# A change to a kernel

A Trainium2 kernel in raw Bass. Each change is traced through the code before it is run; then its result is given, and at the end why.

## The reference

~~~python
import numpy as np
import jax
import jax.numpy as jnp
def _softmax(x, axis=-1):
    return jax.nn.softmax(x, axis=axis)
def _gelu(x):
    return jax.nn.gelu(x, approximate=True)
def _silu(x):
    return jax.nn.silu(x)
def _sigmoid(x):
    return jax.nn.sigmoid(x)
def _layernorm(x, axis=-1, eps=1e-05):
    m = jnp.mean(x, axis=axis, keepdims=True)
    v = jnp.var(x, axis=axis, keepdims=True)
    return (x - m) / jnp.sqrt(v + eps)
def _scatter_add(tgt, idx, src, axis=0):
    return tgt.at[idx].add(src)
def _segment_sum(src, seg, n):
    return jax.ops.segment_sum(src, seg, n)
kernel_name = 'mk_rec_standalone_d1_rec_r8_596371'
def setup_inputs(seed: int=0):
    np.random.seed(seed)
    _w = jnp.asarray
    def _rec_inputs():
        import jax
        import jax.numpy as jnp
        _rk = jax.random.key(seed)
        r_state = -0.000928989 + 1.00043 * jax.random.normal(jax.random.fold_in(_rk, 1), (2048, 256), jnp.float32)
        r_token = jax.random.randint(jax.random.fold_in(_rk, 2), (2048,), 49, 31986, jnp.int32)
        return (r_state, r_token)
    r_state, r_token = _rec_inputs()
    def _L0_rec_setup():
        import jax, jax.numpy as jnp
        import numpy as np
        VOCAB = 4000
        HIDDEN = 256
        NLAYERS = 6
        BATCH = 512
        key = jax.random.key(seed)
        k1, k2, k3, k4 = jax.random.split(key, 4)
        state = jax.random.normal(k1, (BATCH, HIDDEN), dtype=jnp.float32)
        token = jax.random.randint(k2, (BATCH,), 0, VOCAB, dtype=jnp.int32)
        ih = jax.random.normal(k3, (NLAYERS, VOCAB, HIDDEN), dtype=jnp.float32) * 0.02
        hh = jax.random.normal(k4, (NLAYERS, HIDDEN, HIDDEN), dtype=jnp.float32) * 0.02
        return {'state': state, 'token': token, 'ih': ih, 'hh': hh}
    _L0_rec_all = _L0_rec_setup()
    _L0_rec_in = {k: v for k, v in _L0_rec_all.items() if k in ('ih', 'hh')}
    del _L0_rec_all
    return {'r_state': r_state, 'r_token': r_token, 'L0_rec_ih': _L0_rec_in['ih'], 'L0_rec_hh': _L0_rec_in['hh']}
def reference(r_state, r_token, L0_rec_ih, L0_rec_hh):
    import jax
    import jax.numpy as jnp
    def _L0_rec_ref(state, token, ih, hh):
        import jax, jax.numpy as jnp
        import numpy as np
        VOCAB = 4000
        HIDDEN = 256
        NLAYERS = 6
        BATCH = 512
        n_layers = ih.shape[0]
        for i in range(n_layers):
            gate = ih[i][token]
            state = jnp.tanh(state + jnp.matmul(state, hh[i]) * gate)
        return state
    y = _L0_rec_ref(r_state, r_token, L0_rec_ih, L0_rec_hh)
    return y
_drawn_inputs = setup_inputs
def setup_inputs(seed=0):
    import zlib
    import numpy as np
    out = dict(_drawn_inputs(seed))
    spreads = {}
    factors = {'L0_rec_ih': 3.854, 'L0_rec_hh': 3.835}
    for name, (base, spread) in spreads.items():
        noise = np.random.default_rng([zlib.crc32(name.encode()), seed]).standard_normal(out[name].shape)
        drawn = base * np.exp(spread * noise) if base else spread * noise
        out[name] = jnp.asarray(drawn.astype(out[name].dtype))
    for name, factor in factors.items():
        out[name] = (out[name] * factor).astype(out[name].dtype)
    return out
~~~

## The kernel

This version passes the check below.

~~~python
import concourse.bass as bass
from concourse import mybir
from contextlib import ExitStack
def gated_recurrence(nc, token, state_cols, state_rows, weights, gate_rows, out):
    fp32, fp16 = mybir.dt.float32, mybir.dt.float16
    i32, u32 = mybir.dt.int32, mybir.dt.uint32
    ALU = mybir.AluOpType
    ACT = mybir.ActivationFunctionType
    P = 128
    ROWS = token.shape[0]
    LAYERS, _, KC, HID = weights.shape
    VOCAB = gate_rows.shape[0] - (P - 1)
    TILES = ROWS // P
    PAIR = 2
    PAIRS = TILES // PAIR
    LAST = LAYERS - 1
    SPLIT = LAYERS - 1
    order = [(l, q) for l in range(LAYERS) for q in range(PAIRS)]
    at = {lq: i for i, lq in enumerate(order)}
    STEPS = len(order)
    END = STEPS - 1
    DMA_PAIRS = (1, 3, 5, 7)
    LAST_TURN = (LAST - 1, PAIRS - 1)
    TURN_LAG = 3
    HEAD_LAG, HEAD_ROWS_LAG = 3, 1
    REST_LAG, REST_ROWS_LAG = 4, 2
    LAST_ON_DVE = (3, 5, 6, 7)
    WHOLE = 3
    ACT_FILLS = {-1: (4, 6, 9, 11), 0: (13,), 1: (15,)}
    DVE_FILLS = {-1: (3, 5, 7, 8, 10, 12), 0: (14,)}
    GROUPS = ((0, 1), (1, SPLIT))
    SUMS_AT = {0: 0, 2: 1, 3: 2, 4: 3, 5: 4}
    TOTALS_AT = {3: 0, 8: 1}
    HEADS_AT = {3: 0, 9: 1, 17: 2, 25: 3, 33: 4}
    RESTS_AT = {4: 0, 10: 1, 18: 2, 26: 3, 34: 4}
    WARM = 9
    TOP = 14
    STATE_SCALE = float(2 ** 15)
    MANTISSA, BIAS = 23, 127
    INDEX_STEPS, SCALE_STEPS = 3, 4
    LOAD_LAG = 3
    PRODUCTS, TURNED, COPIES = 3, 2, 2
    def by_dma(i):
        return order[i][0] < LAST and order[i][1] in DMA_PAIRS and order[i] != LAST_TURN
    def by_pe(i):
        return order[i][0] < LAST and not by_dma(i)
    def on_pool(i):
        layer, q = order[i]
        return layer > 0 and not (layer == LAST and q in LAST_ON_DVE)
    def pe_turns(i):
        return sum(by_pe(n) for n in range(i + 1))
    def dma_turns(i):
        return sum(by_dma(n) for n in range(i + 1))
    def pool_adds(i):
        return sum(on_pool(n) for n in range(i + 1))
    def vector_adds(i):
        return i + 1 - pool_adds(i)
    def landed(l, q):
        return 16 * (l + 1)
    def cuts(i):
        return [slice(j, j + 1) for j in range(PAIR)] if i == END else [slice(0, PAIR)]
    with ExitStack() as ctx:
        def sb(name, shape, dt):
            return ctx.enter_context(nc.sbuf_tensor(name, shape, dt))
        def ps(name, shape, dt):
            return ctx.enter_context(nc.psum_tensor(name, shape, dt))
        def sem(name):
            return ctx.enter_context(nc.semaphore(name))
        state = sb("state", [P, TILES, HID], fp32)
        first_cols = sb("first_cols", [P, PAIRS, KC, PAIR * P], fp32)
        split_cols = sb("split_cols", [P, PAIRS, 2, PAIR, KC, P], fp16)
        split_rows = sb("split_rows", [P, PAIRS, 2, PAIR, HID], fp16)
        gates = sb("gates", [P, TILES, LAYERS, HID], fp32)
        last_row = sb("last_row", [P, LAYERS * HID], fp32)
        sums = sb("sums", [P, PAIRS, PAIR, HID], fp32)
        w_full = sb("w_full", [P, LAYERS, KC * HID], fp32)
        w_head = sb("w_head", [P, SPLIT, KC * HID], fp16)
        w_rest = sb("w_rest", [P, SPLIT, KC * HID], fp16)
        w_abs = sb("w_abs", [P, KC * HID], fp32)
        w_sum = sb("w_sum", [P, SPLIT], fp32)
        w_total = sb("w_total", [P, SPLIT], fp32)
        w_expo = sb("w_expo", [P, SPLIT], i32)
        w_up = sb("w_up", [P, SPLIT], i32)
        w_down = sb("w_down", [P, SPLIT], i32)
        ones = sb("ones", [P, P], fp32)
        ident = sb("ident", [P, P], fp32)
        tok = sb("tok", [P, TILES], i32)
        wrap = sb("wrap", [P, TILES], fp32)
        tok_wrapped = sb("tok_wrapped", [P, TILES], fp32)
        index = sb("index", [P, TILES], u32)
        limit = sb("limit", [P, 1], i32)
        limit_f = sb("limit_f", [P, 1], fp32)
        products = [ps(f"products{n}", [P, PAIR, HID], fp32) for n in range(PRODUCTS)]
        turned = [ps(f"turned{n}", [P, PAIR, KC, P], fp32) for n in range(TURNED)]
        copies = [ps(f"copies{n}", [P, PAIR, HID], fp32) for n in range(COPIES)]
        spare = ps("spare", [P, PAIR, HID], fp32)
        tok_in = sem("tok_in")
        last_in = sem("last_in")
        w_in = [sem(f"w_in{l}") for l in range(LAYERS)]
        cols_in = [sem(f"cols_in{q}") for q in range(PAIRS)]
        rows_in = [sem(f"rows_in{q}") for q in range(PAIRS)]
        gates_in = [sem(f"gates_in{q}") for q in range(PAIRS)]
        act_filled = sem("act_filled")
        vector_filled = sem("vector_filled")
        ident_zero = sem("ident_zero")
        ident_ready = sem("ident_ready")
        limit_ready = sem("limit_ready")
        ones_ready = sem("ones_ready")
        index_steps = sem("index_steps")
        scale_steps = sem("scale_steps")
        w_sum_ready = sem("w_sum_ready")
        total_ready = sem("total_ready")
        w_head_ready = sem("w_head_ready")
        w_rest_ready = sem("w_rest_ready")
        product_ready = sem("product_ready")
        gated_ready = sem("gated_ready")
        vector_added = sem("vector_added")
        pool_added = sem("pool_added")
        state_ready = sem("state_ready")
        turned_ready = sem("turned_ready")
        turned_in = [sem(f"turned_in{q}") for q in range(PAIRS)]
        copy_ready = sem("copy_ready")
        head_ready = sem("head_ready")
        rest_ready = sem("rest_ready")
        head_rows_ready = sem("head_rows_ready")
        rest_rows_ready = sem("rest_rows_ready")
        stored = sem("stored")
        def pair_rows(t, q):
            return t[:, PAIR * q:PAIR * (q + 1), :]
        def product_bank(i, cut):
            return spare if cut.stop - cut.start < PAIR and cut.start > 0 else products[i % PRODUCTS]
        def turned_bank(i):
            return turned[(pe_turns(i) - 1) % TURNED]
        def copy_bank(i):
            return copies[(dma_turns(i) - 1) % COPIES]
        block = ctx.enter_context(nc.Block())
        @block.sync
        def _(sp):
            def load_cols(q):
                sp.dma_start(first_cols[:, q].rearrange("p c r -> p (c r)"),
                             state_cols[q].rearrange("k c r -> k (c r)")).then_inc(cols_in[q], 16)
            def load_rows(q):
                sp.dma_start(pair_rows(state, q), pair_rows(state_rows, q)).then_inc(rows_in[q], 16)
            def load_weights(l):
                sp.dma_start(w_full[:, l], weights[l].rearrange("p c n -> p (c n)")).then_inc(w_in[l], 16)
            sp.dma_start(tok[:, :], token.rearrange("(p t) -> p t", t=TILES)).then_inc(tok_in, 16)
            sp.dma_start(last_row[:, :], gate_rows[VOCAB - 1:]).then_inc(last_in, 16)
            load_cols(0)
            load_weights(0)
            load_cols(1)
            load_rows(0)
            load_cols(2)
            for i in range(STEPS):
                if i + 3 < PAIRS:
                    sp.wait_ge(product_ready, i + 1)
                    load_cols(i + 3)
                    load_rows(i + 1)
                    load_weights(i + 1)
                elif i + 3 == PAIRS:
                    load_rows(i + 1)
                    load_rows(i + 2)
                if i >= LOAD_LAG and by_dma(i - LOAD_LAG):
                    q = order[i - LOAD_LAG][1]
                    sp.wait_ge(rest_rows_ready, dma_turns(i - LOAD_LAG))
                    sp.dma_start_transpose(split_cols[:, q].rearrange("p s j k r -> p (s j k) r"),
                                           split_rows[:, q].rearrange("p s j n -> p (s j n)")).then_inc(turned_in[q], 16)
            out_v = out.rearrange("(p t) h -> p t h", t=TILES)
            stores = 0
            for i in range(STEPS):
                layer, q = order[i]
                if layer == LAST:
                    for n, cut in enumerate(cuts(i)):
                        stores += 1
                        sp.wait_ge(state_ready, i + 1 + n)
                        sp.dma_start(pair_rows(out_v, q)[:, cut], pair_rows(state, q)[:, cut]).then_inc(stored, 16)
            sp.wait_ge(stored, 16 * stores)
        @block.gpsimd
        def _(pool):
            nc.gpsimd.iota(limit[:, :], pattern=[[0, 1]], base=VOCAB - 1, channel_multiplier=1).then_inc(limit_ready, 1)
            nc.gpsimd.memset(ident[:, :], 0.0).then_inc(ident_zero, 1)
            pool.wait_ge(ident_zero, 1)
            nc.gpsimd.affine_select(out=ident[:, :], in_=ident[:, :], compare_op=ALU.not_equal, fill=1.0,
                                    base=0, pattern=[[-1, P]], channel_multiplier=1).then_inc(ident_ready, 1)
            pool.wait_ge(index_steps, INDEX_STEPS)
            by_act = [t for tiles in ACT_FILLS.values() for t in tiles]
            by_vector = [t for tiles in DVE_FILLS.values() for t in tiles]
            for t in range(TILES):
                offset = bass.IndirectOffsetOnAxis(ap=index[:, t:t + 1], axis=0)
                row = gates[:, t].rearrange("p l h -> p (l h)")
                if t < WHOLE:
                    pool.indirect_dma_start(row, None, gate_rows, offset).then_inc(gates_in[t // PAIR], 16)
                    continue
                if t in by_act:
                    pool.wait_ge(act_filled, by_act.index(t) + 1)
                else:
                    pool.wait_ge(vector_filled, by_vector.index(t) + 1)
                pool.indirect_dma_start(row, None, gate_rows, offset, bounds_check=VOCAB - 1,
                                        oob_is_err=False).then_inc(gates_in[t // PAIR], 16)
            for i in range(STEPS):
                if on_pool(i):
                    q = order[i][1]
                    pool.wait_ge(gated_ready, i + 1)
                    nc.gpsimd.tensor_tensor(sums[:, q], sums[:, q], pair_rows(state, q),
                                            ALU.add).then_inc(pool_added, 1)
        @block.tensor
        def _(pe):
            def first_product(q, j, bank):
                for k in range(KC):
                    last = nc.tensor.matmul(bank[:, j, :], first_cols[:, q, k, j * P:(j + 1) * P],
                                            w_full[:, 0, k * HID:(k + 1) * HID],
                                            start=(k == 0), stop=(k == KC - 1))
                return last
            def split_product(l, q, j, bank):
                terms = [(s, w, k) for k in range(KC) for s, w in ((0, w_head), (0, w_rest), (1, w_head))]
                for n, (s, w, k) in enumerate(terms):
                    last = nc.tensor.matmul(bank[:, j, :], split_cols[:, q, s, j, k, :],
                                            w[:, l - 1, k * HID:(k + 1) * HID],
                                            start=(n == 0), stop=(n == len(terms) - 1))
                return last
            def product(i):
                layer, q = order[i]
                if layer == 0:
                    pe.wait_ge(cols_in[q], 16)
                    if i == 0:
                        pe.wait_ge(w_in[0], 16)
                elif by_dma(at[layer - 1, q]):
                    pe.wait_ge(turned_in[q], landed(layer - 1, q))
                else:
                    pe.wait_ge(rest_ready, pe_turns(at[layer - 1, q]))
                if layer > 0 and q == 0:
                    pe.wait_ge(w_rest_ready, layer)
                if i >= PRODUCTS:
                    pe.wait_ge(gated_ready, i + 1 - PRODUCTS)
                for cut in cuts(i):
                    bank = product_bank(i, cut)
                    for j in range(cut.start, cut.stop):
                        last = first_product(q, j, bank) if layer == 0 else split_product(layer, q, j, bank)
                    last.then_inc(product_ready, 1)
            def turn(i):
                q = order[i][1]
                pe.wait_ge(state_ready, i + 1)
                if pe_turns(i) > TURNED:
                    pe.wait_ge(rest_ready, pe_turns(i) - TURNED)
                for j in range(PAIR):
                    for k in range(KC):
                        last = nc.tensor.transpose(turned_bank(i)[:, j, k, :],
                                                   state[:, PAIR * q + j, k * P:(k + 1) * P], ident[:, :])
                last.then_inc(turned_ready, 1)
            def totals(group):
                lo, hi = GROUPS[group]
                pe.wait_ge(w_sum_ready, hi)
                nc.tensor.matmul(spare[:, 0, lo:hi], ones[:, :], w_sum[:, lo:hi],
                                 start=True, stop=True).then_inc(total_ready, 1)
            pe.wait_ge(ones_ready, 1)
            for _ in range(WARM):
                nc.tensor.matmul(spare[:, 0, 0:P], ones[:, :], ones[:, :], start=True, stop=True)
            pe.wait_ge(ident_ready, 1)
            for i in range(STEPS):
                product(i)
                if i in TOTALS_AT:
                    totals(TOTALS_AT[i])
                if i >= TURN_LAG and by_pe(i - TURN_LAG):
                    turn(i - TURN_LAG)
        @block.scalar
        def _(act):
            def fill(t):
                act.wait_ge(last_in, 16)
                nc.scalar.activation(gates[:, t].rearrange("p l h -> p (l h)"), last_row[:, :],
                                     ACT.Copy).then_inc(act_filled, 1)
            def w_sums(l):
                act.wait_ge(w_in[1 + l], 16)
                if l >= 1:
                    act.wait_ge(w_sum_ready, l)
                nc.scalar.activation(w_abs[:, :], w_full[:, 1 + l, :], ACT.Abs,
                                     accum_out=w_sum[:, l:l + 1]).then_inc(w_sum_ready, 1)
            def w_make_head(l):
                act.wait_ge(scale_steps, (1 if l == 0 else 2) * SCALE_STEPS)
                nc.scalar.activation(w_head[:, l, :], w_full[:, 1 + l, :], ACT.Copy,
                                     scale=w_up[:, :].bitcast(fp32)[:, l:l + 1]).then_inc(w_head_ready, 1)
            def make_head(i):
                q = order[i][1]
                act.wait_ge(turned_ready, pe_turns(i))
                nc.scalar.activation(split_cols[:, q, 0], turned_bank(i)[:, :, :, :], ACT.Copy,
                                     scale=STATE_SCALE).then_inc(head_ready, 1)
            def make_head_rows(i):
                q = order[i][1]
                act.wait_ge(copy_ready, dma_turns(i))
                nc.scalar.activation(split_rows[:, q, 0], copy_bank(i)[:, :, :], ACT.Copy,
                                     scale=STATE_SCALE).then_inc(head_rows_ready, 1)
            def new_state(i):
                q = order[i][1]
                if on_pool(i):
                    act.wait_ge(pool_added, pool_adds(i))
                else:
                    act.wait_ge(vector_added, vector_adds(i))
                for n, cut in enumerate(cuts(i)):
                    if n >= 1:
                        act.wait_ge(vector_added, vector_adds(i) + n)
                    nc.scalar.activation(pair_rows(state, q)[:, cut], sums[:, q, cut], ACT.Tanh).then_inc(state_ready, 1)
                if by_dma(i):
                    if dma_turns(i) > COPIES:
                        act.wait_ge(rest_rows_ready, dma_turns(i) - COPIES)
                    nc.scalar.activation(copy_bank(i)[:, :, :], sums[:, q], ACT.Tanh).then_inc(copy_ready, 1)
            for t in ACT_FILLS[-1]:
                fill(t)
            for i in range(STEPS):
                if i >= HEAD_LAG and by_pe(i - HEAD_LAG):
                    make_head(i - HEAD_LAG)
                if i >= HEAD_ROWS_LAG and by_dma(i - HEAD_ROWS_LAG):
                    make_head_rows(i - HEAD_ROWS_LAG)
                new_state(i)
                for t in ACT_FILLS.get(i, ()):
                    fill(t)
                if i in SUMS_AT:
                    w_sums(SUMS_AT[i])
                if i in HEADS_AT:
                    w_make_head(HEADS_AT[i])
        @block.vector
        def _(dve):
            def fill(t):
                dve.wait_ge(last_in, 16)
                nc.vector.tensor_copy(gates[:, t].rearrange("p l h -> p (l h)"),
                                      last_row[:, :]).then_inc(vector_filled, 1)
            def scales(group):
                lo, hi = GROUPS[group]
                done = group * SCALE_STEPS
                dve.wait_ge(total_ready, group + 1)
                nc.vector.tensor_scalar(w_total[:, lo:hi], spare[:, 0, lo:hi], 2.0 ** -90, None,
                                        ALU.max).then_inc(scale_steps, 1)
                dve.wait_ge(scale_steps, done + 1)
                nc.vector.tensor_scalar(w_expo[:, lo:hi], w_total[:, lo:hi].bitcast(i32), 0x7F800000, None,
                                        ALU.bitwise_and).then_inc(scale_steps, 1)
                dve.wait_ge(scale_steps, done + 2)
                nc.vector.tensor_scalar(w_up[:, lo:hi], w_expo[:, lo:hi], -1.0,
                                        float((2 * BIAS + TOP) << MANTISSA),
                                        ALU.mult, ALU.add).then_inc(scale_steps, 1)
                nc.vector.tensor_scalar(w_down[:, lo:hi], w_expo[:, lo:hi], -float((TOP + 15) << MANTISSA), None,
                                        ALU.add).then_inc(scale_steps, 1)
            def w_make_rest(l):
                dve.wait_ge(w_head_ready, l + 1)
                nc.vector.scalar_tensor_tensor(out=w_rest[:, l, :], in0=w_full[:, 1 + l, :],
                                               scalar=w_up[:, :].bitcast(fp32)[:, l:l + 1], in1=w_head[:, l, :],
                                               op0=ALU.mult, op1=ALU.subtract).then_inc(w_rest_ready, 1)
            def gated(i, n, cut):
                layer, q = order[i]
                dve.wait_ge(product_ready, i + 1 + n)
                if layer == 0:
                    dve.wait_ge(gates_in[q], 16 * PAIR)
                product = product_bank(i, cut)[:, cut]
                g = pair_rows(gates, q)[:, cut, layer, :]
                if layer == 0:
                    nc.vector.tensor_tensor(sums[:, q, cut], product, g, ALU.mult).then_inc(gated_ready, 1)
                else:
                    down = w_down[:, :].bitcast(fp32)[:, layer - 1:layer]
                    nc.vector.scalar_tensor_tensor(out=sums[:, q, cut], in0=product, scalar=down, in1=g,
                                                   op0=ALU.mult, op1=ALU.mult).then_inc(gated_ready, 1)
            def add_state(i, n, cut):
                layer, q = order[i]
                dve.wait_ge(gated_ready, i + 1 + n)
                if layer == 0:
                    dve.wait_ge(rows_in[q], 16)
                nc.vector.tensor_tensor(sums[:, q, cut], sums[:, q, cut], pair_rows(state, q)[:, cut],
                                        ALU.add).then_inc(vector_added, 1)
            def make_rest(i):
                q = order[i][1]
                dve.wait_ge(head_ready, pe_turns(i))
                nc.vector.scalar_tensor_tensor(out=split_cols[:, q, 1], in0=turned_bank(i)[:, :, :, :],
                                               scalar=STATE_SCALE, in1=split_cols[:, q, 0], op0=ALU.mult,
                                               op1=ALU.subtract).then_inc(rest_ready, 1)
            def make_rest_rows(i):
                q = order[i][1]
                dve.wait_ge(head_rows_ready, dma_turns(i))
                nc.vector.scalar_tensor_tensor(out=split_rows[:, q, 1], in0=copy_bank(i)[:, :, :], scalar=STATE_SCALE,
                                               in1=split_rows[:, q, 0], op0=ALU.mult,
                                               op1=ALU.subtract).then_inc(rest_rows_ready, 1)
            nc.vector.memset(ones[:, :], 1.0).then_inc(ones_ready, 1)
            dve.wait_ge(limit_ready, 1)
            nc.vector.tensor_copy(limit_f[:, :], limit[:, :]).then_inc(limit_ready, 1)
            dve.wait_ge(tok_in, 16)
            nc.vector.tensor_scalar(wrap[:, :], tok[:, :], 0.0, float(VOCAB), ALU.is_lt,
                                    ALU.mult).then_inc(index_steps, 1)
            dve.wait_ge(index_steps, 1)
            nc.vector.tensor_tensor(tok_wrapped[:, :], tok[:, :], wrap[:, :], ALU.add).then_inc(index_steps, 1)
            dve.wait_ge(index_steps, 2)
            dve.wait_ge(limit_ready, 2)
            nc.vector.tensor_scalar(index[:, :], tok_wrapped[:, :], 0.0, limit_f[:, 0:1], ALU.max,
                                    ALU.min).then_inc(index_steps, 1)
            for t in DVE_FILLS[-1]:
                fill(t)
            for i in range(STEPS):
                for n, cut in enumerate(cuts(i)):
                    gated(i, n, cut)
                    if n == 0 and i >= REST_LAG and by_pe(i - REST_LAG):
                        make_rest(i - REST_LAG)
                    if n == 0 and i >= REST_ROWS_LAG and by_dma(i - REST_ROWS_LAG):
                        make_rest_rows(i - REST_ROWS_LAG)
                    if not on_pool(i):
                        add_state(i, n, cut)
                for t in DVE_FILLS.get(i, ()):
                    fill(t)
                if i in TOTALS_AT:
                    scales(TOTALS_AT[i])
                if i in RESTS_AT:
                    w_make_rest(RESTS_AT[i])
def kernel(**inputs):
    import numpy as _np
    import concourse.bacc as _bacc
    from concourse import mybir as _mybir
    from concourse.bass_utils import run_bass_kernel_spmd as _run
    state = _np.asarray(inputs["r_state"])
    token = _np.asarray(inputs["r_token"])
    ih = _np.asarray(inputs["L0_rec_ih"])
    hh = _np.asarray(inputs["L0_rec_hh"])
    rows, hid = state.shape
    layers, vocab, _ = ih.shape
    tiles, chunks = rows // 128, hid // 128
    gate_rows = ih.transpose(1, 0, 2).reshape(vocab, layers * hid)
    gate_rows = _np.concatenate([gate_rows, _np.repeat(gate_rows[-1:], 127, axis=0)])
    host = {
        "token": token,
        "state_cols": state.reshape(128, tiles // 2, 2, chunks, 128).transpose(1, 4, 3, 2, 0).reshape(
            tiles // 2, 128, chunks, 256),
        "state_rows": state.reshape(128, tiles, hid),
        "weights": hh.reshape(layers, chunks, 128, hid).transpose(0, 2, 1, 3),
        "gate_rows": gate_rows,
    }
    nc = _bacc.Bacc("TRN2", target_bir_lowering=False, num_devices=1)
    arrays, args = {}, []
    for name, a in host.items():
        a = _np.ascontiguousarray(a)
        arrays[f"in_{name}"] = a
        args.append(nc.dram_tensor(f"in_{name}", a.shape, _mybir.dt.from_np(a.dtype), kind="ExternalInput").ap())
    args.append(nc.dram_tensor("out_0", (rows, hid), _mybir.dt.float32, kind="ExternalOutput").ap())
    gated_recurrence(nc, *args)
    r = _run(nc, [arrays], core_ids=[0])
    return r.results[0]["out_0"]
~~~

## The check

Each version is built for the chip and then run in the instruction-level simulator with its race detector on. The run must end, and the outputs must be finite and agree with the reference within bounds. A version can fail by a data race, a semaphore race, a deadlock, NaN or inf, wrong values, a read of memory that it has not written, or a refusal by the build. The simulator fills memory that was never written with NaN and refuses most reads of bytes that still belong to an earlier tile.

## Change 1, to the kernel above

~~~diff
--- before.py
+++ after.py
@@ -25,9 +25,9 @@
     HEAD_LAG, HEAD_ROWS_LAG = 3, 1
     REST_LAG, REST_ROWS_LAG = 4, 2
     LAST_ON_DVE = (3, 5, 6, 7)
-    WHOLE = 3
-    ACT_FILLS = {-1: (4, 6, 9, 11), 0: (13,), 1: (15,)}
-    DVE_FILLS = {-1: (3, 5, 7, 8, 10, 12), 0: (14,)}
+    WHOLE = 2
+    ACT_FILLS = {-1: (2, 4, 6, 8), 0: (10, 12), 1: (14,)}
+    DVE_FILLS = {-1: (3, 5, 7), 0: (9, 11), 1: (13, 15)}
     GROUPS = ((0, 1), (1, SPLIT))
     SUMS_AT = {0: 0, 2: 1, 3: 2, 4: 3, 5: 4}
     TOTALS_AT = {3: 0, 8: 1}
@@ -71,7 +71,8 @@
         split_cols = sb("split_cols", [P, PAIRS, 2, PAIR, KC, P], fp16)
         split_rows = sb("split_rows", [P, PAIRS, 2, PAIR, HID], fp16)
         gates = sb("gates", [P, TILES, LAYERS, HID], fp32)
-        last_row = sb("last_row", [P, LAYERS * HID], fp32)
+        last_row = sb("last_row", [1, LAYERS * HID], fp32)
+        last_rows = sb("last_rows", [P, LAYERS * HID], fp32)
         sums = sb("sums", [P, PAIRS, PAIR, HID], fp32)
         w_full = sb("w_full", [P, LAYERS, KC * HID], fp32)
         w_head = sb("w_head", [P, SPLIT, KC * HID], fp16)
@@ -91,11 +92,16 @@
         limit = sb("limit", [P, 1], i32)
         limit_f = sb("limit_f", [P, 1], fp32)
         products = [ps(f"products{n}", [P, PAIR, HID], fp32) for n in range(PRODUCTS)]
-        turned = [ps(f"turned{n}", [P, PAIR, KC, P], fp32) for n in range(TURNED)]
-        copies = [ps(f"copies{n}", [P, PAIR, HID], fp32) for n in range(COPIES)]
-        spare = ps("spare", [P, PAIR, HID], fp32)
+        turned0 = ps("turned0", [P, PAIR, KC, P], fp32)
+        copies0 = ps("copies0", [P, PAIR, HID], fp32)
+        later = ps("later", [P, 3, PAIR * HID], fp32)
+        turned = [turned0, later[:, 0, :].rearrange("p (j k r) -> p j k r", j=PAIR, k=KC)]
+        copies = [copies0, later[:, 1, :].rearrange("p (j h) -> p j h", j=PAIR)]
+        spare = later[:, 2, :].rearrange("p (j h) -> p j h", j=PAIR)
         tok_in = sem("tok_in")
         last_in = sem("last_in")
+        spread_ready = sem("spread_ready")
+        last_rows_ready = sem("last_rows_ready")
         w_in = [sem(f"w_in{l}") for l in range(LAYERS)]
         cols_in = [sem(f"cols_in{q}") for q in range(PAIRS)]
         rows_in = [sem(f"rows_in{q}") for q in range(PAIRS)]
@@ -131,8 +137,12 @@
             return spare if cut.stop - cut.start < PAIR and cut.start > 0 else products[i % PRODUCTS]
         def turned_bank(i):
             return turned[(pe_turns(i) - 1) % TURNED]
+        def totals_bank(group):
+            return spare if group > 0 else copies0
         def copy_bank(i):
             return copies[(dma_turns(i) - 1) % COPIES]
+        def all_filled(engine):
+            engine.wait_ge(vector_filled, sum(len(tiles) for tiles in DVE_FILLS.values()))
         block = ctx.enter_context(nc.Block())
         @block.sync
         def _(sp):
@@ -144,7 +154,7 @@
             def load_weights(l):
                 sp.dma_start(w_full[:, l], weights[l].rearrange("p c n -> p (c n)")).then_inc(w_in[l], 16)
             sp.dma_start(tok[:, :], token.rearrange("(p t) -> p t", t=TILES)).then_inc(tok_in, 16)
-            sp.dma_start(last_row[:, :], gate_rows[VOCAB - 1:]).then_inc(last_in, 16)
+            sp.dma_start(last_row[:, :], gate_rows[VOCAB - 1:VOCAB]).then_inc(last_in, 16)
             load_cols(0)
             load_weights(0)
             load_cols(1)
@@ -241,6 +251,8 @@
                 pe.wait_ge(state_ready, i + 1)
                 if pe_turns(i) > TURNED:
                     pe.wait_ge(rest_ready, pe_turns(i) - TURNED)
+                elif pe_turns(i) == TURNED:
+                    all_filled(pe)
                 for j in range(PAIR):
                     for k in range(KC):
                         last = nc.tensor.transpose(turned_bank(i)[:, j, k, :],
@@ -249,11 +261,17 @@
             def totals(group):
                 lo, hi = GROUPS[group]
                 pe.wait_ge(w_sum_ready, hi)
-                nc.tensor.matmul(spare[:, 0, lo:hi], ones[:, :], w_sum[:, lo:hi],
+                if group > 0:
+                    all_filled(pe)
+                nc.tensor.matmul(totals_bank(group)[:, 0, lo:hi], ones[:, :], w_sum[:, lo:hi],
                                  start=True, stop=True).then_inc(total_ready, 1)
             pe.wait_ge(ones_ready, 1)
             for _ in range(WARM):
-                nc.tensor.matmul(spare[:, 0, 0:P], ones[:, :], ones[:, :], start=True, stop=True)
+                nc.tensor.matmul(copies0[:, 0, 0:P], ones[:, :], ones[:, :], start=True, stop=True)
+            pe.wait_ge(last_in, 16)
+            for n in range(3):
+                nc.tensor.matmul(later[:, n, :], ones[0:1, :], last_row[:, n * PAIR * HID:(n + 1) * PAIR * HID],
+                                 start=True, stop=True).then_inc(spread_ready, 1)
             pe.wait_ge(ident_ready, 1)
             for i in range(STEPS):
                 product(i)
@@ -264,8 +282,8 @@
         @block.scalar
         def _(act):
             def fill(t):
-                act.wait_ge(last_in, 16)
-                nc.scalar.activation(gates[:, t].rearrange("p l h -> p (l h)"), last_row[:, :],
+                act.wait_ge(last_rows_ready, 3)
+                nc.scalar.activation(gates[:, t].rearrange("p l h -> p (l h)"), last_rows[:, :],
                                      ACT.Copy).then_inc(act_filled, 1)
             def w_sums(l):
                 act.wait_ge(w_in[1 + l], 16)
@@ -300,6 +318,10 @@
                 if by_dma(i):
                     if dma_turns(i) > COPIES:
                         act.wait_ge(rest_rows_ready, dma_turns(i) - COPIES)
+                    elif dma_turns(i) == COPIES:
+                        all_filled(act)
+                    else:
+                        act.wait_ge(scale_steps, 1)
                     nc.scalar.activation(copy_bank(i)[:, :, :], sums[:, q], ACT.Tanh).then_inc(copy_ready, 1)
             for t in ACT_FILLS[-1]:
                 fill(t)
@@ -318,14 +340,13 @@
         @block.vector
         def _(dve):
             def fill(t):
-                dve.wait_ge(last_in, 16)
                 nc.vector.tensor_copy(gates[:, t].rearrange("p l h -> p (l h)"),
-                                      last_row[:, :]).then_inc(vector_filled, 1)
+                                      later[:, :, :].rearrange("p b n -> p (b n)")).then_inc(vector_filled, 1)
             def scales(group):
                 lo, hi = GROUPS[group]
                 done = group * SCALE_STEPS
                 dve.wait_ge(total_ready, group + 1)
-                nc.vector.tensor_scalar(w_total[:, lo:hi], spare[:, 0, lo:hi], 2.0 ** -90, None,
+                nc.vector.tensor_scalar(w_total[:, lo:hi], totals_bank(group)[:, 0, lo:hi], 2.0 ** -90, None,
                                         ALU.max).then_inc(scale_steps, 1)
                 dve.wait_ge(scale_steps, done + 1)
                 nc.vector.tensor_scalar(w_expo[:, lo:hi], w_total[:, lo:hi].bitcast(i32), 0x7F800000, None,
@@ -385,6 +406,10 @@
             dve.wait_ge(limit_ready, 2)
             nc.vector.tensor_scalar(index[:, :], tok_wrapped[:, :], 0.0, limit_f[:, 0:1], ALU.max,
                                     ALU.min).then_inc(index_steps, 1)
+            for n in range(3):
+                dve.wait_ge(spread_ready, n + 1)
+                nc.vector.tensor_copy(last_rows[:, n * PAIR * HID:(n + 1) * PAIR * HID],
+                                      later[:, n, :]).then_inc(last_rows_ready, 1)
             for t in DVE_FILLS[-1]:
                 fill(t)
             for i in range(STEPS):
~~~

### Trace

1. The diff, hunk by hunk.
- `WHOLE` goes from 3 to 2. The fill tables become ACT 2,4,6,8 / 10,12 / 14 and DVE 3,5,7 / 9,11 / 13,15.
- `last_row` shrinks to one partition, and `last_rows` [128, 1536] fp32 is new.
- `turned[1]`, `copies[1]` and `spare` become views of one PSUM tensor `later` [128, 3, 512]. `spread_ready` and `last_rows_ready` are new semaphores.
- `totals_bank` gives `copies0` for group 0 and `spare` for group 1. `all_filled` waits on `vector_filled`.
- SP loads one row into `last_row`.
- `turn` gains a wait at its second turn.
- `totals` uses the new bank and waits for group 1. The warm matmuls move to `copies0`, and three spreading matmuls write `later`.
- ACT `fill` reads `last_rows` after `last_rows_ready` 3.
- `new_state` gains two waits ahead of the tanh into `copy_bank(i)`.
- DVE `fill` reads `later` and loses its `last_in` wait. `scales` reads `totals_bank`. Three copies into `last_rows` precede the first fills.

2. Fill tables. `by_act` = 2,4,6,8,10,12,14 and `by_vector` = 3,5,7,9,11,13,15. Together with the whole tiles 0 and 1 that covers 16 tiles. Pool walks t upward, and each list is in issue order, so tile 9 waits `vector_filled` 4 and tile 14 waits `act_filled` 7. Pair 0 needs tiles 0 and 1, neither filled; pair 1 needs 2 and 3, both filled in the -1 round. The fills of round 1 (13, 14, 15) serve pairs 6 and 7, reached later. No cycle arises here.

3. Space in PSUM. `products` take 3 banks of 2 x 256 x 4 = 2048 bytes, `turned0` and `copies0` one each, `later` 3 x 2048 bytes. That is 8 banks, exactly the size of PSUM. SBUF gains about 6 KiB per partition, a small growth.

4. The spreading matmuls. `ones[0:1, :]` is [1, 128], the moving slice is [1, 512], and the output is one bank, which is the Trainium skill's PSUM limit of 512 fp32 columns. Each contraction has one term, the row value times 1.0, so every partition gets the row. PE waits `ones_ready` and `last_in` 16, so both operands are written. All three slices, 3 x 512 = 1536 columns, are covered.

5. Who reads `later` before it is written? The DVE copies wait `spread_ready` 1, 2, 3 in turn, and the DVE fills come after those waits on the same engine, so the removed `last_in` wait is replaced. While DVE reads bank 0 of `later`, PE writes another bank, so no two engines share a bank. ACT reads `last_rows` only after 3 increments of `last_rows_ready`.

6. Reuse of `later`. DVE fills total 3 + 2 + 2 = 7, and `all_filled` waits for 7. The first use of `turned[1]` is the second PE turn, `turn(2)` at PE trip 5, behind `elif pe_turns(i) == TURNED`. The first use of `copies[1]` is by i = 3, `dma_turns(3)` = 2, behind `all_filled(act)`. `spare` is first written by `totals(1)` at trip 8, behind `all_filled(pe)`. The DVE fills finish at DVE trip 1, so taken alone none of these waits closes a cycle.

7. Reuse of `copies0`. Warm matmuls and `totals(0)` are both PE and in order. `scales(0)` reads `copies0[:, 0, 0:1]` on DVE. ACT's first write of it is at i = 1: `by_dma(1)` holds since order[1] = (0, 1) with 1 in `DMA_PAIRS`, and `dma_turns(1)` = 1. The branches `> COPIES` and `== COPIES` both fail, so ACT takes `act.wait_ge(scale_steps, 1)`. That orders the write behind the DVE read. Can the increment arrive while ACT stands there?

8. The first increment of `scale_steps` is the first instruction of `scales(0)`. `TOTALS_AT = {3: 0, 8: 1}` puts that call at the end of DVE trip 3. No line outside `scales` increments this semaphore. Its PE side is reachable: `totals(0)` follows `product(3)` at PE trip 3. `product(3)` needs `gated_ready` 1, and `totals(0)` needs `w_sum_ready` 1, which `w_sums(0)` at ACT trip 0 gives (`SUMS_AT` has 0: 0).

9. DVE up to that call, by hand.
- Trip 0: gated(0), add_state(0), fills 9, 11.
- Trip 1: gated(1), add_state(1), fills 13, 15.
- Trip 2: gated(2), add_state(2). `make_rest_rows` would be for i = 0, and pair 0 is not by DMA.
- Trip 3: gated(3), then `i >= REST_ROWS_LAG and by_dma(i - REST_ROWS_LAG)` with `REST_ROWS_LAG` = 2 gives `make_rest_rows(1)`. Its first line is `dve.wait_ge(head_rows_ready, dma_turns(i))`, value 1.
This stands inside the cut loop, ahead of `if i in TOTALS_AT: scales(...)`.

10. `head_rows_ready` 1 comes from `make_head_rows(1)`. With `HEAD_ROWS_LAG` = 1 that is ACT trip 2, after all of ACT trip 1. ACT trip 1 stops inside `new_state(1)` at `wait_ge(scale_steps, 1)`, and `make_head_rows(1)` also needs `copy_ready` 1 from the tanh behind that wait. So ACT waits for `scales(0)` on DVE, and DVE waits in `make_rest_rows(1)` for ACT, before `scales(0)`. Each queue runs in order, so neither can step past its wait. The cycle depends on no timing.

11. The rest. The last step writes `spare` through `product_bank`; `product` waits `gated_ready` 45, long after DVE trip 8 read the group 1 total. `turned_bank` and `copy_bank` views keep shapes [128, 2, 2, 128] and [128, 2, 256]. The DVE fill reads 1536 contiguous fp32 over three banks; the Trainium skill's advanced-details page allows one instruction to read several PSUM banks.

12. Weighing. Fill order, `later` reuse and operand shapes close. No unordered access shows before the stall. The wait `scale_steps` 1 at ACT trip 1 against `head_rows_ready` 1 at DVE trip 3 is a certain cycle on every schedule; PE, SP and Pool then starve behind it. The forecast is that the run stops in a deadlock early in layer 0.

Verdict before the run: it deadlocks (chance of passing: 3 in 100).

### Result

The version was refused by the build.

~~~text
AssertionError: ran out of SBUF while allocating tensor w_rest (dt.float16[128, 5, 512]); need 5120B, have 2912B (base=226432, top=229344)
  line 459, in kernel: gated_recurrence(nc, *args)
  line 79, in gated_recurrence: w_rest = sb("w_rest", [P, SPLIT, KC * HID], fp16)
  line 64, in sb: return ctx.enter_context(nc.sbuf_tensor(name, shape, dt))
~~~

## Trying a fix

The build message: `w_rest` needs 5120 bytes per partition and 2912 remain below top 229344. `last_row` has one partition but still reserves 1536 x 4 = 6144 bytes on all 128; `last_rows` adds 6144. With 2912 left and 8704 or more due for `w_rest`, `w_abs`, `ones`, `ident` and the small tensors, a full 6144 must go. The row is dead after three spreading matmuls, and `sums` is first written by `gated(0)`, after DVE's wait for `spread_ready` 3. So partition 0 of `sums[0:1, 0:3]` can hold it without a new wait. Steps 7 to 10 also show a cycle: ACT waits for `scales(0)`, DVE stands in `make_rest_rows(1)` before it. Group 0 at trip 2 puts the total's read first.

~~~diff
--- before.py
+++ after.py
@@ -31,5 +31,5 @@
     GROUPS = ((0, 1), (1, SPLIT))
     SUMS_AT = {0: 0, 2: 1, 3: 2, 4: 3, 5: 4}
-    TOTALS_AT = {3: 0, 8: 1}
+    TOTALS_AT = {2: 0, 8: 1}
     HEADS_AT = {3: 0, 9: 1, 17: 2, 25: 3, 33: 4}
     RESTS_AT = {4: 0, 10: 1, 18: 2, 26: 3, 34: 4}
@@ -72,7 +72,7 @@
         split_rows = sb("split_rows", [P, PAIRS, 2, PAIR, HID], fp16)
         gates = sb("gates", [P, TILES, LAYERS, HID], fp32)
-        last_row = sb("last_row", [1, LAYERS * HID], fp32)
         last_rows = sb("last_rows", [P, LAYERS * HID], fp32)
         sums = sb("sums", [P, PAIRS, PAIR, HID], fp32)
+        last_row = sums[0:1, 0:LAYERS // PAIR].rearrange("p q j h -> p (q j h)")
         w_full = sb("w_full", [P, LAYERS, KC * HID], fp32)
         w_head = sb("w_head", [P, SPLIT, KC * HID], fp16)
~~~

SBUF returns to the passing kernel's total, since `last_rows` replaces the old `last_row` byte for byte. `totals(0)` at PE trip 2 needs only `w_sums(0)` of ACT trip 0, and DVE trips 0 to 2 wait for nothing behind ACT's new wait, so the cycle opens. The remaining risks are the race detector's view of the shared `sums` bytes and of the PSUM views, and the build's handling of the fill over three banks. They look moderate. Chance of passing: 82 in 100.

The patched version passed the check.

The run confirms both hunks together, in the simulator and not on a chip; neither ran alone. They cure the space fault and the traced cycle. "8704 or more due" is false: the tensors come to 8556 bytes unpadded. So at least 5644 must go, not "a full 6144". Given up: `product(3)` now queues behind `w_sums(0)`. Calling `scales(0)` ahead of DVE trip 3's cut loop would also break the cycle.

## Why change 1 failed

The space rule is the SBUF capacity, in the Trainium skill's SBUF page 224 KiB less about 16 KiB of scratch, with a one-partition tensor counted at its full row size. Before the change all tensors came to 212332 bytes unpadded, against about 212992: nearly full, but inside. Nothing cycled there, as ACT's tanh into the first copy bank waited for no total: the totals had `spare`, which `copy_bank` never uses.

The trace in hindsight. Step 3 went wrong: "SBUF gains about 6 KiB per partition, a small growth." The 6144 bytes were right, but were called small without a total. The `sb(...)` lines give one: 212332 before and 218476 after, unpadded, against about 208 KiB. Slack was at most about 500 bytes, so the sum was owed. Step 1's "`last_row` shrinks to one partition" is true of the shape and frees no space.

Steps 7 to 10 found a second fault, and it holds on recount. That hang was not run, because no program was built. The patched version does not have it: `TOTALS_AT = {2: 0, 8: 1}` runs `totals(0)` and `scales(0)` at trip 2, ahead of `make_rest_rows(1)`. Step 12 ranked this hang first, though a refusal by the build comes before any wait.

To carry over. When a change adds an SBUF tensor to a kernel that already holds large tensors, add up all the allocations per partition first, and count a one-partition tensor at its full row size.
